# A change to a kernel

A Trainium2 kernel in Tile. Each change is traced through the code before it is run; then its result is given, and at the end why.

## The inputs

From the reference program:

~~~python
kernel_name = 'mk_gnn_preln_d1_gnn_r8_d8cb73'
_drawn_inputs = setup_inputs
def setup_inputs(seed: int=0):
    np.random.seed(seed)
    _w = jnp.asarray
    def _rec_inputs():
        import jax
        import jax.numpy as jnp
        _gk = jax.random.key(seed)
        x = -0.0001006 + 1 * jax.random.normal(jax.random.fold_in(_gk, 1), (12500, 48), jnp.float32)
        src = jax.random.randint(jax.random.fold_in(_gk, 2), (400000,), 0, 12500, jnp.int32)
        dst = jnp.minimum((12500 * jax.random.uniform(jax.random.fold_in(_gk, 3), (400000,)) ** 2.0).astype(jnp.int32), 99999)
        _o = jnp.argsort(dst, stable=True)
        src = src[_o]
        dst = dst[_o]
        edge_attr_32 = 0.000189758 + 1.00013 * jax.random.normal(jax.random.fold_in(_gk, 11), (400000, 32), jnp.float32)
        return (x, src, dst, edge_attr_32)
    x, src, dst, edge_attr_32 = _rec_inputs()
    def _L0_gnn_setup():
        import jax, jax.numpy as jnp
        import numpy as np
        N_NODES = 12500
        key = jax.random.key(seed)
        k1, k2, k3, k4, k5, k6 = jax.random.split(key, 6)
        node_dim, edge_dim, hidden = (48, 32, 128)
        E = 200000
        x = jax.random.normal(k1, (N_NODES, node_dim), dtype=jnp.float32)
        edge_index = jax.random.randint(k2, (2, E), 0, N_NODES, dtype=jnp.int64)
        edge_attr = jax.random.normal(k3, (E, edge_dim), dtype=jnp.float32)
        in_dim = 2 * node_dim + edge_dim
        s1 = 1.0 / np.sqrt(in_dim)
        s2 = 1.0 / np.sqrt(hidden)
        W1 = jax.random.uniform(k4, (in_dim, hidden), minval=-s1, maxval=s1, dtype=jnp.float32)
        b1 = jax.random.uniform(k5, (hidden,), minval=-s1, maxval=s1, dtype=jnp.float32)
        W2 = jax.random.uniform(k6, (hidden, node_dim), minval=-s2, maxval=s2, dtype=jnp.float32)
        b2 = jnp.zeros((node_dim,), dtype=jnp.float32)
        return {'x': x, 'edge_index': edge_index, 'edge_attr': edge_attr, 'W1': W1, 'b1': b1, 'W2': W2, 'b2': b2}
    _L0_gnn_all = _L0_gnn_setup()
    _L0_gnn_in = {k: v for k, v in _L0_gnn_all.items() if k in ('W1', 'b1', 'W2', 'b2')}
    del _L0_gnn_all
    return {'x': x, 'src': src, 'dst': dst, 'edge_attr_32': edge_attr_32, 'L0_gnn_W1': _L0_gnn_in['W1'], 'L0_gnn_b1': _L0_gnn_in['b1'], 'L0_gnn_W2': _L0_gnn_in['W2'], 'L0_gnn_b2': _L0_gnn_in['b2']}
def setup_inputs(seed=0):
    import zlib
    import numpy as np
    out = dict(_drawn_inputs(seed))
    spreads = {'L0_gnn_b2': (0.0, 0.1)}
    factors = {}
    for name, (base, spread) in spreads.items():
        noise = np.random.default_rng([zlib.crc32(name.encode()), seed]).standard_normal(out[name].shape)
        drawn = base * np.exp(spread * noise) if base else spread * noise
        out[name] = jnp.asarray(drawn.astype(out[name].dtype))
    for name, factor in factors.items():
        out[name] = (out[name] * factor).astype(out[name].dtype)
    return out
~~~

## The kernel

This version passes the check below. Parts that the changes do not touch are left out, as marked.

~~~python
from contextlib import ExitStack
import concourse.bass as bass
import concourse.tile as tile
from concourse import mybir
from concourse.masks import make_identity
from concourse._compat import with_exitstack
F32 = mybir.dt.float32
I32 = mybir.dt.int32
AF = mybir.ActivationFunctionType
ALU = mybir.AluOpType
AX = mybir.AxisListType
PSUM = bass.MemoryType.PSUM
DRAM = bass.MemoryType.DRAM
P = 128
N, D, DE, HID, E = 12500, 48, 32, 128, 400000
NR = 98
NPAD = P * NR
ROWS = 99 * P
NT = E // P
T = 8
CE = T * P
NCH = (NT + T - 1) // T
W = 80
GQ = 12
OFF = -(NCH - 3) % GQ
L = 1024
FAR = L - W
END_L = 4 * W
MID = FAR / 2
BLK = 512
STORE = 2
NOUT = NPAD + L
PIECES = 8
PIECE = NOUT // PIECES
FIRST = 8 * T
HALF = (W - 1) / 2
K = W + DE
I16 = mybir.dt.int16
U8 = mybir.dt.uint8
COLS = 1
ROWS0 = 1
END = NT // T
PARTS = (
    (True, 0, 24, 1), (True, 24, 18, 28), (True, 42, 12, 48),
    (False, 54, 28, 60), (False, 82, 32, 88),
)
PART = sum(n for _, _, n, _ in PARTS)
BASE = 120
RPART = 14
BT0 = 16512
SEG0 = 123424
SEG_SIZE = 8 * L
SEG, NEXT, SEG2 = 135, 136, 137
PLACE0 = 138
WIDTH = 140
SLOTS = (NCH + 2 + P - 1) // P
MOST = 32
def tiles_of(first, part):
    n = (END - first) * part // P
    return [first + (P * (j + 1) + part - 1) // part - 1 for j in range(n)]
BYCOLS = tiles_of(COLS, PART)
BYROWS = tiles_of(ROWS0, RPART)
EPS = 1e-5
G = 5
GTPI = 125
GNIT = NT // GTPI
GNACC = 4
def node_tables(nc, tc, keep, bt, x, ident, w1, b1, tab_a, tab_b, loads, most, check, rest):
    slices = [(0, 8), (8, 16), (24, 20), (44, 20), (64, 20), (84, 14)]
    ns = len(slices)
    x_v = x.rearrange("(p r) d -> p r d", p=P)
    tb_v = tab_b[:NPAD, :].rearrange("(p r) h -> p r h", p=P)
    ta_v = tab_a[:NPAD, :].rearrange("(p r) h -> p r h", p=P)
    with ExitStack() as es:
        node = es.enter_context(tc.tile_pool(name="node", bufs=3))
        ps_t = es.enter_context(tc.tile_pool(name="ps_t", bufs=3, space=PSUM))
        ps_n = es.enter_context(tc.tile_pool(name="ps_n", bufs=3, space=PSUM))
        ps_s = es.enter_context(tc.tile_pool(name="ps_s", bufs=1, space=PSUM))
        es.enter_context(tc.manual_schedule())
        eps = keep.tile([P, 1], F32, name="eps")
        nc.vector.memset(eps, EPS)
        wb = keep.tile([2 * D, 2, HID], F32, name="wb")
        wa = keep.tile([2 * D + 1, 2, HID], F32, name="wa")
        nc.vector.memset(wb, 0.0)
        nc.vector.memset(wa, 0.0)
        xs = []
        for j, (r0, rb) in enumerate(slices):
            t = keep.tile([P, rb, D], F32, name=f"xs{j}")
            nc.sync.dma_start(t, x_v[:, r0 : r0 + rb, :])
            xs.append(t)
        for k in range(2):
            nc.scalar.dma_start(wb[k * D : (k + 1) * D, k, :], w1[D : 2 * D, :])
        for k in range(2):
            nc.scalar.dma_start(wa[k * D : (k + 1) * D, k, :], w1[:D, :])
            nc.scalar.dma_start(wa[2 * D :, k, :], b1.rearrange("(o h) -> o h", o=1))
        first = keep.tile([P, 1], F32, name="first")
        nc.scalar.activation(first, eps, AF.Sqrt)
        hts = []
        for j, (r0, rb) in enumerate(slices):
            ht = keep.tile([2 * D + 1, rb // 2, P], F32, name=f"ht{j}")
            nc.gpsimd.memset(ht[2 * D :, :, :], 1.0)
            hts.append(ht)
        loads()
        each = ps_s.tile([P, 2, NR], F32, name="each")
        total, rstd = each[:, 0, :], each[:, 1, :]
        sqs = {}
        def centre(j):
            r0, rb = slices[j]
            h = xs[j]
            of = total[:, r0 : r0 + rb]
            nc.vector.tensor_reduce(of, h, AX.X, ALU.add)
            nc.vector.scalar_tensor_tensor(
                h, of.unsqueeze(2).to_broadcast([P, rb, D]), -1.0 / D, h,
                op0=ALU.mult, op1=ALU.add,
            )
            sqs[j] = node.tile([P, rb, D], F32, name="sq")
            nc.scalar.activation(sqs[j], h, AF.Square)
        def scale(j):
            r0, rb = slices[j]
            h = xs[j]
            of = rstd[:, r0 : r0 + rb]
            var = node.tile([P, rb], F32, name="var")
            nc.vector.tensor_reduce(var, sqs.pop(j), AX.X, ALU.add)
            std = node.tile([P, rb], F32, name="std")
            nc.scalar.activation(std, var, AF.Sqrt, bias=eps, scale=1.0 / D)
            nc.vector.reciprocal(of, std)
            nc.vector.tensor_mul(h, h, of.unsqueeze(2).to_broadcast([P, rb, D]))
        def turn(j):
            rb = slices[j][1]
            h = xs[j]
            for g in range(0, rb // 2, 4):
                n = min(4, rb // 2 - g)
                p_t = ps_t.tile([2 * D, 4, P], F32, name="p_t")
                for q in range(n):
                    nc.tensor.transpose(
                        p_t[:, q, :],
                        h[:, 2 * (g + q) : 2 * (g + q) + 2, :].rearrange("p r d -> p (r d)"),
                        ident,
                    )
                nc.scalar.activation(hts[j][: 2 * D, g : g + n, :], p_t[:, :n, :], AF.Relu)
        def table(j, wt, tv, dve):
            r0, rb = slices[j]
            rows = wt.shape[0]
            t = node.tile([P, rb, HID], F32, name="tab")
            for g in range(0, rb // 2, 2):
                n = min(2, rb // 2 - g)
                p_n = ps_n.tile([P, 2, 2 * HID], F32, name="p_n")
                for q in range(n):
                    nc.tensor.matmul(
                        p_n[:, q, :], hts[j][:rows, g + q, :],
                        wt.rearrange("k a h -> k (a h)"), start=True, stop=True,
                    )
                to = t[:, 2 * g : 2 * (g + n), :].rearrange("p r h -> p (r h)")
                of = p_n[:, :n, :].rearrange("p q h -> p (q h)")
                if dve and g % 4:
                    nc.vector.tensor_copy(to, of)
                else:
                    nc.scalar.copy(to, of)
            nc.sync.dma_start(tv[:, r0 : r0 + rb, :], t)
        def turned(j):
            r0, rb = slices[j]
            bt_v = bt.rearrange("h (p r) -> h p r", r=NR)
            for g in range(0, rb // 2, 4):
                n = min(4, rb // 2 - g)
                for k in range(2):
                    p_n = ps_n.tile([P, 2, 2 * HID], F32, name="p_n")
                    of = p_n.rearrange("h a b -> h (a b)")[:, : n * P]
                    nc.tensor.matmul(
                        of, wb[:, k, :],
                        hts[j][: 2 * D, g : g + n, :].rearrange("k q p -> k (q p)"),
                        start=True, stop=True,
                    )
                    r = r0 + 2 * g + k
                    to = bt_v[:, :, r : r + 2 * n - 1 : 2].rearrange("h p q -> h q p")
                    of = of.rearrange("h (q p) -> h q p", p=P)
                    if k:
                        nc.vector.tensor_copy(to, of)
                    else:
                        nc.scalar.copy(to, of)
        for i in range(ns + 3):
            if i < ns:
                centre(i)
            if 0 <= i - 1 < ns:
                scale(i - 1)
            if 0 <= i - 2 < ns:
                turn(i - 2)
            if i == ns + 1:
                most()
            if i == ns + 2:
                check()
            if 0 <= i - 3 < ns:
                table(i - 3, wb, tb_v, i >= ns)
        for j in range(ns):
            turned(j)
        for j in range(ns):
            table(j, wa, ta_v, True)
        rest()
def windows(nc, tc, gp, bt, ident, idx, x_t, tab_a, tab_b, dst, edge_t, w1, w2s, b2s, out_t):
    srci, rel, bw, wrow, last, degs = idx
    with ExitStack() as es:
        seg = es.enter_context(tc.tile_pool(name="segs", bufs=1))
        segs = [seg.tile([P, 2, L], F32, name=f"seg{k}") for k in range(2)]
        one = es.enter_context(tc.tile_pool(name="wone", bufs=1))
        ld = es.enter_context(tc.tile_pool(name="ld", bufs=3))
        gtp = es.enter_context(tc.tile_pool(name="gtp", bufs=3))
        wp = es.enter_context(tc.tile_pool(name="wp", bufs=3))
        ps_p = es.enter_context(tc.tile_pool(name="ps_p", bufs=2, space=PSUM))
        ps_g = es.enter_context(tc.tile_pool(name="ps_g", bufs=2, space=PSUM))
        ps_f = es.enter_context(tc.tile_pool(name="ps_f", bufs=1, space=PSUM))
        xp = es.enter_context(tc.tile_pool(name="xp", bufs=2))
        ps_w = es.enter_context(tc.tile_pool(name="ps_w", bufs=1, space=PSUM))
        wnum = ps_w.tile([P, W], F32, name="wnum")
        nc.vector.tensor_scalar_add(wnum, wrow, -HALF)
        bt8 = bt.bitcast(U8)
        for _, _, n, at in PARTS:
            nc.vector.tensor_scalar(
                last[:, :, at : at + n], last[:, :, at : at + n], 4, BT0,
                op0=ALU.mult, op1=ALU.add,
            )
        rows_at = slice(BASE, BASE + 1 + RPART)
# ... lines 221 to 238 left out
        for k in range(3):
            rhs = one.tile([P, HID], F32, name=f"rhs{k}")
# ... lines 241 to 245 left out
        def group(c):
            return divmod(c + OFF, GQ)
        def begin(g):
            return max(0, g * GQ - OFF)
        def numbers(c, at, n, engine):
            got = []
            for k in range(0, n, MOST):
                got += nc.values_load_multi_w_load_instructions(
                    last[c % P : c % P + 1, c // P, at + k : at + min(k + MOST, n)],
                    engines=[engine], min_val=0, max_val=1 << 23,
                    skip_runtime_bounds_check_because="numbers of nodes, and what is made of them",
                )[1]
            return got
        def node(n):
            return n.with_bounds(min_val=0, max_val=N - 1)
        def rows(c, nodes):
            for k, n in enumerate(nodes):
                e = (c - ROWS0) * RPART + k
                of = BYROWS[e // P]
                if of not in gss:
                    gss[of] = gtp.tile([P, HID], F32, name="gs")
                n = n.with_bounds(min_val=0, max_val=4 * HID * (N - 1))
                nc.sync.dma_start(
                    gss[of].bitcast(U8)[e % P : e % P + 1, :],
                    tab8[bass.ds(n, 4 * HID)].rearrange("(o h) -> o h", o=1),
                )
        regs = {}
        def load(c, part):
            dve, first, n, at = PARTS[part]
            n = max(0, min(n, len(BYCOLS) * P - ((c - COLS) * PART + first))) if c >= COLS else 0
            engine = mybir.EngineType.DVE if dve else mybir.EngineType.Activation
            if part == 0 and 2 <= c < NCH + 2:
                base, *nodes = numbers(c, at - 1, n + 1, engine)
                st[c - 2]["base"] = base
            else:
                nodes = numbers(c, at, n, engine) if n else []
            regs[c, part] = nodes
        def columns(c, part):
            dve, first, _, _ = PARTS[part]
            copy = nc.vector.tensor_copy if dve else nc.scalar.copy
            for k, at in enumerate(regs.pop((c, part), [])):
                j, e = divmod((c - COLS) * PART + first + k, P)
                of = BYCOLS[j]
                if of not in gts:
                    gts[of] = gtp.tile([HID, P], F32, name="gt")
                at = at.with_bounds(
                    min_val=BT0, max_val=BT0 + 4 * (N - 1), guaranteed_mod_val=0, out_of_modulus=4
                ) - BT0
                copy(gts[of][:, e : e + 1], bt8[:, bass.ds(at, 4)].bitcast(F32))
        def prepare(c):
            n = min(T, NT - c * T)
            at = c * CE
            m = max(0, min(RPART, len(BYROWS) * P - (c - ROWS0) * RPART)) if c >= ROWS0 else 0
            base, *nodes = numbers(c, BASE, 1 + m, mybir.EngineType.SP)
            rhs = rhss[c % 3]
            base = base.with_bounds(min_val=0, max_val=4 * HID * (N - 1))
            nc.sync.dma_start(
                rhs.bitcast(U8)[:W, :],
                taba8[bass.ds(base, 4 * HID * W)].rearrange("(w h) -> w h", w=W),
            )
            lhs = ld.tile([P, CE], F32, name="lhs")
            nc.sync.dma_start(lhs[W:K, : n * P], edge_t[:, at : at + n * P])
            row = ld.tile([W, CE], I16, name="row")
            nc.sync.dma_start(
                row[:, : n * P],
                dst[at : at + n * P].rearrange("(o e) -> o e", o=1).to_broadcast([W, n * P]),
            )
            st[c] = dict(n=n, rows=nodes)
            gb = gp.tile([P, T, HID], F32, name="gb")
            for t in range(n - (c in BYCOLS) - (c in BYROWS)):
                nc.gpsimd.indirect_dma_start(
                    out=gb[:, t, :], out_offset=None, in_=tab_b[:, :],
                    in_offset=bass.IndirectOffsetOnAxis(
                        ap=srci[:, c * T + t : c * T + t + 1], axis=0
                    ),
                )
            deg = degs[c % 3]
            nc.vector.tensor_scalar(
                lhs[:W, : n * P], row[:, : n * P], bw[:, c : c + 1], None,
                op0=ALU.is_equal, op1=ALU.add, accum_out=deg[:, :1],
            )
            load(c, 1)
            columns(c, 0)
            hot = wp.tile([P, T, W], F32, name="hot")
            nc.vector.tensor_tensor(
                hot[:, :n, :], wnum.unsqueeze(1).to_broadcast([P, n, W]),
                rel[:, c * T : c * T + n].unsqueeze(2).to_broadcast([P, n, W]), op=ALU.is_equal,
            )
            load(c, 2)
            st[c].update(rhs=rhs, lhs=lhs, gb=gb, deg=deg, hot=hot)
        def before(c):
            s = st[c]
            n = s["n"]
            pre = ps_p.tile([P, T, HID], F32, name="pre")
            for t in range(n):
                nc.tensor.matmul(
                    pre[:, t, :], s["lhs"][:K, t * P : (t + 1) * P], s["rhs"][:K, :],
                    start=True, stop=c not in BYCOLS or t < n - 1,
                )
            s["pre"], s["added"] = pre, n - (c in BYCOLS)
        def turned(c):
            if c in BYCOLS:
                s = st[c]
                nc.tensor.matmul(
                    s["pre"][:, s["n"] - 1, :], gts.pop(c), ident, start=False, stop=True
                )
        def hidden(c):
            s = st[c]
            n, m, pre = s["n"], s["added"], s["pre"]
            h = wp.tile([P, T, HID], F32, name="hid")
            g = m - (c in BYROWS)
            nc.vector.tensor_add(h[:, :g, :], pre[:, :g, :], s["gb"][:, :g, :])
            if g < m:
                nc.vector.tensor_add(h[:, g, :], pre[:, g, :], gss.pop(c))
            if m < n:
                nc.scalar.activation(h[:, m, :], pre[:, m, :], AF.Relu)
            nc.scalar.activation(h[:, :m, :], h[:, :m, :], AF.Relu)
            s["h"] = h
        def fold(c):
            s = st[c]
            n = s["n"]
            p_g = ps_g.tile([HID, 2, W], F32, name="p_g")
            for t in range(n):
                nc.tensor.matmul(
                    p_g[:, 0, :], s["h"][:, t, :], s["hot"][:, t, :], start=t == 0, stop=t == n - 1
                )
            nc.tensor.matmul(p_g[:, 1, :], s["deg"], ident[:W, :W], start=True, stop=True)
            s["p_g"] = p_g
        def add(c):
            s = st.pop(c)
            k = group(c)[0] % 2
            of = SEG0 + k * SEG_SIZE
            at = s["base"].with_bounds(
                min_val=of, max_val=of + 4 * FAR, guaranteed_mod_val=0, out_of_modulus=4
            ) - of
            to = segs[k].bitcast(U8)[:, :, bass.ds(at, 4 * W)].bitcast(F32)
            nc.vector.tensor_add(to, to, s["p_g"])
        xs = {}
        def segment_load(g):
            first, = numbers(begin(g), SEG, 1, mybir.EngineType.SP)
            xs[g] = xp.tile([D, L], F32, name="xseg")
            n = L if begin(g + 1) < NCH else END_L
            nc.sync.dma_start(xs[g][:, :n], x_t[:, bass.ds(node(first), n)])
        def segment_next(g):
            old, new = segs[g % 2], segs[(g + 1) % 2]
            if g > 0:
                for k in range(2):
                    nc.vector.memset(new[:, k, W:], 0.0)
            of, = numbers(begin(g), NEXT, 1, mybir.EngineType.DVE)
            nc.vector.tensor_copy(
                new[:, :, :W], old[:, :, bass.ds(of.with_bounds(min_val=0, max_val=FAR), W)]
            )
        def segment_sum(g, k, n):
            seg, s = segs[g % 2], slice(k * BLK, k * BLK + n)
            p_f = ps_f.tile([D, BLK], F32, name="p_f")
            nc.tensor.matmul(p_f[:, :n], w2s, seg[:, 0, s], start=True, stop=False)
            nc.tensor.matmul(p_f[:, :n], b2s[:1, :], seg[:1, 1, s], start=False, stop=True)
            nc.vector.tensor_add(xs[g][:, s], xs[g][:, s], p_f[:, :n])
        def segment_store(g, n):
            first, = numbers(begin(g), SEG, 1, mybir.EngineType.SP)
            nc.sync.dma_start(out_t[:, bass.ds(node(first), n)], xs.pop(g)[:, :n])
# ... lines 407 to 445 left out
def general(nc, tc, bt, ident, x_t, tab_a, tab_b, src_it, dst_it, dst, edge_t, w1, w2s, b2s,
            accs, out_t):
    with ExitStack() as es:
        one = es.enter_context(tc.tile_pool(name="gone", bufs=1))
        idxp = es.enter_context(tc.tile_pool(name="gidx", bufs=2))
        chp = es.enter_context(tc.tile_pool(name="gch", bufs=2))
        gp = es.enter_context(tc.tile_pool(name="gg", bufs=3))
        wp = es.enter_context(tc.tile_pool(name="gw", bufs=2))
        ps_p = es.enter_context(tc.tile_pool(name="g_p", bufs=2, space=PSUM))
        ps_g = es.enter_context(tc.tile_pool(name="g_g", bufs=1, space=PSUM))
        ps_m = es.enter_context(tc.tile_pool(name="g_m", bufs=1, space=PSUM))
        before = one.tile([P, P], F32, name="before")
# ... lines 458 to 464 left out
        spare = one.tile([P, 1], F32, name="spare")
        nc.gpsimd.iota(spare, pattern=[[0, 1]], base=NPAD, channel_multiplier=1,
                       allow_small_or_imprecise_dtypes=True)
        w1e = one.tile([DE, HID], F32, name="w1e")
        nc.scalar.dma_start(w1e, w1[2 * D :, :])
        zeros = one.tile([P, ROWS // P * D], F32, name="zeros")
# ... lines 471 to 473 left out
        with tc.For_i(0, GNIT, 1) as it:
            srci = idxp.tile([P, GTPI], I32, name="gsrci")
            nc.sync.dma_start(srci, src_it[bass.ds(it * P, P), :])
            dsti = idxp.tile([P, GTPI], I32, name="gdsti")
            nc.sync.dma_start(dsti, dst_it[bass.ds(it * P, P), :])
            to_spare = idxp.tile([P, GTPI], F32, name="to_spare")
            nc.vector.tensor_scalar(to_spare, dsti, -1.0, spare, op0=ALU.mult, op1=ALU.add)
            for g in range(GTPI // G):
                at = it * (GTPI * P) + g * G * P
                edges = chp.tile([DE, G * P], F32, name="gedges")
                nc.sync.dma_start(edges, edge_t[:, bass.ds(at, G * P)])
                rows = chp.tile([P, G, P], I32, name="grows")
# ... lines 486 to 490 left out
                ga = gp.tile([P, G, HID], F32, name="gga")
                gb = gp.tile([P, G, HID], F32, name="ggb")
# ... lines 493 to 500 left out
                same = wp.tile([P, G, P], F32, name="same")
# ... lines 502 to 505 left out
                again = wp.tile([P, G, P], F32, name="again")
                nc.vector.tensor_mul(again, same, before.unsqueeze(1).to_broadcast([P, G, P]))
                dup = wp.tile([P, G], F32, name="dup")
                nc.vector.tensor_reduce(dup, again, AX.X, ALU.max)
                nc.vector.tensor_mul(dup, dup, to_spare[:, cols])
                dest = wp.tile([P, G], I32, name="dest")
                nc.vector.tensor_tensor(dest, dup, dsti[:, cols], op=ALU.add)
                pre = ps_p.tile([P, G, HID], F32, name="gpre")
# ... lines 514 to 517 left out
                h = wp.tile([P, G, HID], F32, name="ghid")
# ... lines 519 to 521 left out
                p_g = ps_g.tile([HID, G, P], F32, name="gp_g")
                for t in range(G):
                    nc.tensor.matmul(p_g[:, t, :], h[:, t, :], same[:, t, :], start=True, stop=True)
                agg = wp.tile([HID, G, P], F32, name="gagg")
                nc.scalar.copy(agg, p_g)
                p_m = ps_m.tile([P, G, D], F32, name="gp_m")
# ... lines 528 to 530 left out
                msg = wp.tile([P, G, D], F32, name="gmsg")
# ... lines 532 to 539 left out
        with tc.tile_pool(name="gfin", bufs=1) as fin, tc.tile_pool(
            name="g_f", bufs=1, space=PSUM
        ) as ps_f:
            for r0 in range(0, NR, 14):
                s = slice(r0, r0 + 14)
                got = []
                for k in range(GNACC):
                    a = fin.tile([P, 14, D], F32, name=f"a{k}")
# ... lines 548 to 554 left out
                for r in range(14):
                    p_f = ps_f.tile([D, P], F32, name="p_f")
# ... lines 557 to 580 left out
):
    nc = tc.nc
    first = ctx.enter_context(tc.tile_pool(name="first", bufs=1))
    bt = first.tile([HID, NPAD], F32, name="bt")
    const = ctx.enter_context(tc.tile_pool(name="const", bufs=1))
    dram = ctx.enter_context(tc.tile_pool(name="dram", bufs=1, space=DRAM))
    tab_a = dram.tile([ROWS, HID], F32, name="tab_a")
    tab_b = dram.tile([NPAD, HID], F32, name="tab_b")
    accs = [dram.tile([ROWS, D], F32, name=f"acc{k}") for k in range(GNACC)]
    ident = const.tile([P, P], F32, name="ident")
    make_identity(nc, ident)
    w2s = const.tile([HID, D], F32, name="w2s")
    b2s = const.tile([P, D], F32, name="b2s")
    zrow = const.tile([P, HID], F32, name="zrow")
    nc.gpsimd.memset(zrow, 0.0)
    wrow = const.tile([P, W], F32, name="wrow")
    nc.gpsimd.iota(wrow, pattern=[[1, W]], base=0, channel_multiplier=0,
                   allow_small_or_imprecise_dtypes=True)
    wcol = const.tile([P, 1], F32, name="wcol")
    nc.gpsimd.iota(wcol, pattern=[[0, 1]], base=0, channel_multiplier=1,
                   allow_small_or_imprecise_dtypes=True)
    srci = const.tile([P, NT], I32, name="srci")
    rel = const.tile([P, NT], F32, name="rel")
    bw = const.tile([W, NCH], F32, name="bw")
    flag = const.tile([1, 1], I32, name="flag")
    last = const.tile([P, SLOTS, WIDTH], I32, name="last")
    degs = []
    for k in range(3):
        deg = const.tile([W, P], F32, name=f"deg{k}")
        nc.gpsimd.memset(deg, 0.0)
        degs.append(deg)
    gp = ctx.enter_context(tc.tile_pool(name="gp", bufs=6))
    with tc.tile_pool(name="keep", bufs=1) as keep, tc.tile_pool(
        name="ps_c", bufs=1, space=PSUM
    ) as ps_c:
        def loads():
            nc.sync.dma_start(dsts, dst_cols)
            nc.sync.dma_start(b0f, first_f.rearrange("(o c) -> o c", o=1).to_broadcast([P, NCH]))
            nc.sync.dma_start(far, places)
            nc.sync.dma_start(srci[:, :FIRST], src_cols[:, :FIRST])
            nc.sync.dma_start(last, src_last)
            nc.sync.dma_start(tab_a[NPAD:, :], zrow)
            nc.gpsimd.tensor_scalar_add(b0f, b0f, HALF)
            full = NT // T
            nc.gpsimd.tensor_tensor(
                rel[:, : full * T].rearrange("p (c t) -> p c t", t=T),
                dsts[:, : full * T].rearrange("p (c t) -> p c t", t=T),
                b0f[:, :full].unsqueeze(2).to_broadcast([P, full, T]), op=ALU.subtract,
            )
            if NT > full * T:
                nc.gpsimd.tensor_tensor(
                    rel[:, full * T :], dsts[:, full * T :],
                    b0f[:, full:].to_broadcast([P, NT - full * T]), op=ALU.subtract,
                )
            nc.gpsimd.tensor_tensor(dsts, rel, rel, op=ALU.mult)
            nc.gpsimd.tensor_tensor(off[:, :2, :], far[:, 1:3, :], far[:, :2, :], op=ALU.subtract)
            nc.gpsimd.tensor_tensor(off[:, 2, :], off[:, 0, :], off[:, 1, :], op=ALU.add)
            nc.gpsimd.tensor_tensor(off[:, 3, :], off[:, 0, :], far[:, 3, :], op=ALU.add)
            nc.gpsimd.tensor_scalar_add(off, off, -MID)
            nc.gpsimd.tensor_tensor(far, off, off, op=ALU.mult)
            spare = keep.tile([P, D], F32, name="spare")
            nc.gpsimd.indirect_dma_start(
                out=spare, out_offset=None, in_=x[:, :],
                in_offset=bass.IndirectOffsetOnAxis(ap=srci[:, :1], axis=0),
            )
        def rest():
            nc.sync.dma_start(w2s, w2)
            nc.sync.dma_start(b2s, b2.rearrange("(o d) -> o d", o=1).to_broadcast([P, D]))
            nc.sync.dma_start(srci[:, FIRST:], src_cols[:, FIRST:])
        furthest = keep.tile([P, 1], F32, name="furthest")
        widest = keep.tile([P, 1], F32, name="widest")
        far = keep.tile([P, 4, SLOTS], F32, name="far")
        off = keep.tile([P, 4, SLOTS], F32, name="off")
        def most():
            nc.vector.tensor_reduce(furthest, dsts, AX.X, ALU.max)
            nc.vector.tensor_reduce(
                widest, far.rearrange("p k c -> p (k c)"), AX.X, ALU.max
            )
            nc.vector.tensor_scalar(furthest, furthest, HALF * HALF, None, op0=ALU.is_gt)
            nc.vector.tensor_scalar(widest, widest, MID * MID, None, op0=ALU.is_gt)
            nc.vector.tensor_tensor(furthest, furthest, widest, op=ALU.max)
        def check():
            p_c = ps_c.tile([1, P], F32, name="p_c")
            nc.tensor.transpose(p_c, furthest, ident)
            out_of = keep.tile([1, 1], F32, name="out_of")
            nc.vector.tensor_reduce(out_of, p_c, AX.X, ALU.max)
            nc.vector.tensor_scalar(flag, out_of, 0.5, None, op0=ALU.is_gt)
            nc.vector.tensor_scalar_add(wcol, wcol, -HALF)
            nc.vector.tensor_scalar(bw, b0f[:W, :], wcol[:W, :], None, op0=ALU.add)
        dsts = keep.tile([P, NT], F32, name="dsts")
        b0f = keep.tile([P, NCH], F32, name="b0f")
        node_tables(nc, tc, keep, bt, x, ident, w1, b1, tab_a, tab_b, loads, most, check, rest)
    outside = nc.values_load(flag[:1, :1], min_val=0, max_val=1)
    with tc.If(outside == 0) as cmp:
        windows(nc, tc, gp, bt, ident, (srci, rel, bw, wrow, last, degs), x_t, tab_a, tab_b, dst16, edge_t,
                w1, w2s, b2s, out_t)
    with cmp.Else():
        general(nc, tc, bt, ident, x_t, tab_a, tab_b, src_it, dst_it, dst, edge_t, w1, w2s, b2s,
                accs, out_t)
def kernel(x, src, dst, edge_attr_32, L0_gnn_W1, L0_gnn_b1, L0_gnn_W2, L0_gnn_b2):
    import numpy as np
    import concourse.bacc as bacc
    from concourse.bass_utils import run_bass_kernel_spmd
    src, dst = np.asarray(src), np.asarray(dst)
    def by_lane(idx):
        a = idx.reshape(GNIT, GTPI, P).transpose(0, 2, 1)
        return np.ascontiguousarray(a).reshape(GNIT * P, GTPI)
    by_tile = src.reshape(NT, P)
    numbers = np.zeros((SLOTS * P, WIDTH), np.int32)
    first = dst[::CE]
    of = (np.arange(NCH) + OFF) // GQ
    seg = first[np.maximum(of * GQ - OFF, 0)]
    nxt = first[np.minimum(of * GQ - OFF + GQ, NCH - 1)]
    numbers[2 : NCH + 2, PARTS[0][3] - 1] = first
    numbers[2 : NCH + 2, SEG2] = seg
    numbers[2 : NCH + 2, PLACE0] = SEG0 + of % 2 * SEG_SIZE
    numbers[:NCH, BASE] = first
    numbers[:NCH, SEG] = seg
# ... lines 699 to 701 left out
    for _, k, n, at in PARTS:
        numbers[COLS : COLS + len(cols), at : at + n] = cols[:, k : k + n]
    in_rows = np.array(BYROWS) * T + T - 1 - np.isin(BYROWS, BYCOLS)
    rows = by_tile[in_rows].reshape(-1)
    rows = np.pad(rows, (0, -len(rows) % RPART)).reshape(-1, RPART)
    numbers[ROWS0 : ROWS0 + len(rows), BASE + 1 : BASE + 1 + RPART] = rows
    last = np.ascontiguousarray(numbers.reshape(SLOTS, P, WIDTH).transpose(1, 0, 2))
# ... lines 709 to 732 left out
    args = [
        nc.dram_tensor(f"in_{k}", a.shape, mybir.dt.from_np(a.dtype), kind="ExternalInput").ap()
        for k, a in arrays.items()
    ]
    args.append(nc.dram_tensor("out_x", (D, NOUT), F32, kind="ExternalOutput").ap())
# ... lines 738 to 742 left out
~~~

## The check

Each version is built for the chip and then run in the instruction-level simulator with its race detector on. The run must end, and the outputs must be finite and agree with the reference within bounds. A version can fail by a data race, a semaphore race, a deadlock, NaN or inf, wrong values, a read of memory that it has not written, or a refusal by the build. The simulator fills memory that was never written with NaN and refuses most reads of bytes that still belong to an earlier tile. Tile gives a tile its slot at its first write; tiles of one tag take their slots in the order in which the code first writes them, while other ready work may be reordered; a deadlock over slots is found when the kernel is built.

## Change 1, to the kernel above

~~~diff
--- before.py
+++ after.py
@@ -32,12 +32,15 @@
 NOUT = NPAD + L
 PIECES = 8
 PIECE = NOUT // PIECES
-FIRST = 8 * T
+XC = 5
+XD = 64
+XSLICES = ((0, 16), (16, 16), (32, 8))
+FIRST = 16 * T
 HALF = (W - 1) / 2
 K = W + DE
 I16 = mybir.dt.int16
 U8 = mybir.dt.uint8
-COLS = 1
+COLS = XC
 ROWS0 = 1
 END = NT // T
 PARTS = (
@@ -48,7 +51,7 @@
 BASE = 120
 RPART = 14
 BT0 = 16512
-SEG0 = 123424
+SEG0 = 134176
 SEG_SIZE = 8 * L
 SEG, NEXT, SEG2 = 135, 136, 137
 PLACE0 = 138
@@ -65,59 +68,78 @@
 GTPI = 125
 GNIT = NT // GTPI
 GNACC = 4
-def node_tables(nc, tc, keep, bt, x, ident, w1, b1, tab_a, tab_b, loads, most, check, rest):
+def node_tables(nc, tc, keep, bt, x, srci, src_cols, ident, w1, b1, wb, tab_a, tab_b, xh, loads,
+                most, check, rest):
     slices = [(0, 8), (8, 16), (24, 20), (44, 20), (64, 20), (84, 14)]
     ns = len(slices)
+    nx = len(XSLICES)
     x_v = x.rearrange("(p r) d -> p r d", p=P)
     tb_v = tab_b[:NPAD, :].rearrange("(p r) h -> p r h", p=P)
     ta_v = tab_a[:NPAD, :].rearrange("(p r) h -> p r h", p=P)
     with ExitStack() as es:
         node = es.enter_context(tc.tile_pool(name="node", bufs=3))
-        ps_t = es.enter_context(tc.tile_pool(name="ps_t", bufs=3, space=PSUM))
-        ps_n = es.enter_context(tc.tile_pool(name="ps_n", bufs=3, space=PSUM))
+        tabs = es.enter_context(tc.tile_pool(name="tabs", bufs=3))
+        ps_t = es.enter_context(tc.tile_pool(name="ps_t", bufs=2, space=PSUM))
+        ps_n = es.enter_context(tc.tile_pool(name="ps_n", bufs=2, space=PSUM))
         ps_s = es.enter_context(tc.tile_pool(name="ps_s", bufs=1, space=PSUM))
         es.enter_context(tc.manual_schedule())
+        nc.sync.dma_start(srci[:, :FIRST], src_cols[:, :FIRST])
         eps = keep.tile([P, 1], F32, name="eps")
         nc.vector.memset(eps, EPS)
-        wb = keep.tile([2 * D, 2, HID], F32, name="wb")
-        wa = keep.tile([2 * D + 1, 2, HID], F32, name="wa")
-        nc.vector.memset(wb, 0.0)
-        nc.vector.memset(wa, 0.0)
-        xs = []
+        wa = keep.tile([P, HID], F32, name="wa")
+        xs, sizes, at = [], [], []
         for j, (r0, rb) in enumerate(slices):
-            t = keep.tile([P, rb, D], F32, name=f"xs{j}")
-            nc.sync.dma_start(t, x_v[:, r0 : r0 + rb, :])
+            t = keep.tile([P, rb, XD], F32, name=f"xs{j}")
+            nc.sync.dma_start(t[:, :, :D], x_v[:, r0 : r0 + rb, :])
             xs.append(t)
-        for k in range(2):
-            nc.scalar.dma_start(wb[k * D : (k + 1) * D, k, :], w1[D : 2 * D, :])
-        for k in range(2):
-            nc.scalar.dma_start(wa[k * D : (k + 1) * D, k, :], w1[:D, :])
-            nc.scalar.dma_start(wa[2 * D :, k, :], b1.rearrange("(o h) -> o h", o=1))
+            sizes.append(rb)
+            at.append(r0)
+        for j, (t0, n) in enumerate(XSLICES):
+            t = keep.tile([P, n, XD], F32, name=f"xg{j}")
+            for k in range(n):
+                c, e = divmod(k, T)
+                to = c * T + 2 * (e % (T // 2)) + e // (T // 2)
+                nc.gpsimd.indirect_dma_start(
+                    out=t[:, to, :D], out_offset=None, in_=x[:, :],
+                    in_offset=bass.IndirectOffsetOnAxis(
+                        ap=srci[:, t0 + k : t0 + k + 1], axis=0
+                    ),
+                )
+            xs.append(t)
+            sizes.append(n)
+            at.append(NR + t0)
+        for t in xs:
+            nc.vector.memset(t[:, :, D:], 1.0)
+        for k in range(0, P, XD):
+            nc.scalar.dma_start(wb[k : k + D, :], w1[D : 2 * D, :])
+        for k in range(0, P, XD):
+            nc.scalar.dma_start(wa[k : k + D, :], w1[:D, :])
+            nc.scalar.dma_start(wa[k + D : k + D + 1, :], b1.rearrange("(o h) -> o h", o=1))
         first = keep.tile([P, 1], F32, name="first")
         nc.scalar.activation(first, eps, AF.Sqrt)
-        hts = []
-        for j, (r0, rb) in enumerate(slices):
-            ht = keep.tile([2 * D + 1, rb // 2, P], F32, name=f"ht{j}")
-            nc.gpsimd.memset(ht[2 * D :, :, :], 1.0)
-            hts.append(ht)
+        hts = [
+            keep.tile([P, rb // 2, P], F32, name=f"ht{j}") for j, (_, rb) in enumerate(slices)
+        ] + list(xh)
         loads()
-        each = ps_s.tile([P, 2, NR], F32, name="each")
+        each = ps_s.tile([P, 2, NR + XC * T], F32, name="each")
         total, rstd = each[:, 0, :], each[:, 1, :]
         sqs = {}
         def centre(j):
-            r0, rb = slices[j]
-            h = xs[j]
+            r0, rb = at[j], sizes[j]
+            h = xs[j][:, :, :D]
             of = total[:, r0 : r0 + rb]
             nc.vector.tensor_reduce(of, h, AX.X, ALU.add)
             nc.vector.scalar_tensor_tensor(
                 h, of.unsqueeze(2).to_broadcast([P, rb, D]), -1.0 / D, h,
                 op0=ALU.mult, op1=ALU.add,
             )
-            sqs[j] = node.tile([P, rb, D], F32, name="sq")
+            sqs[j] = hts[j].rearrange("p q e -> p (q e)")[:, : rb * D].rearrange(
+                "p (r d) -> p r d", d=D
+            )
             nc.scalar.activation(sqs[j], h, AF.Square)
         def scale(j):
-            r0, rb = slices[j]
-            h = xs[j]
+            r0, rb = at[j], sizes[j]
+            h = xs[j][:, :, :D]
             of = rstd[:, r0 : r0 + rb]
             var = node.tile([P, rb], F32, name="var")
             nc.vector.tensor_reduce(var, sqs.pop(j), AX.X, ALU.add)
@@ -126,76 +148,86 @@
             nc.vector.reciprocal(of, std)
             nc.vector.tensor_mul(h, h, of.unsqueeze(2).to_broadcast([P, rb, D]))
         def turn(j):
-            rb = slices[j][1]
+            rb = sizes[j]
             h = xs[j]
             for g in range(0, rb // 2, 4):
                 n = min(4, rb // 2 - g)
-                p_t = ps_t.tile([2 * D, 4, P], F32, name="p_t")
+                p_t = ps_t.tile([P, 4, P], F32, name="p_t")
                 for q in range(n):
                     nc.tensor.transpose(
                         p_t[:, q, :],
                         h[:, 2 * (g + q) : 2 * (g + q) + 2, :].rearrange("p r d -> p (r d)"),
                         ident,
                     )
-                nc.scalar.activation(hts[j][: 2 * D, g : g + n, :], p_t[:, :n, :], AF.Relu)
-        def table(j, wt, tv, dve):
+                nc.scalar.activation(hts[j][:, g : g + n, :], p_t[:, :n, :], AF.Relu)
+        def table(j, wt, rows, tv, dve):
             r0, rb = slices[j]
-            rows = wt.shape[0]
-            t = node.tile([P, rb, HID], F32, name="tab")
-            for g in range(0, rb // 2, 2):
-                n = min(2, rb // 2 - g)
-                p_n = ps_n.tile([P, 2, 2 * HID], F32, name="p_n")
+            t = tabs.tile([P, rb, HID], F32, name="tab")
+            t_v = t.rearrange("p (q k) h -> p k q h", k=2)
+            for g in range(0, rb // 2, 4):
+                n = min(4, rb // 2 - g)
+                p_n = ps_n.tile([P, 2, 4, HID], F32, name="p_n")
                 for q in range(n):
-                    nc.tensor.matmul(
-                        p_n[:, q, :], hts[j][:rows, g + q, :],
-                        wt.rearrange("k a h -> k (a h)"), start=True, stop=True,
-                    )
-                to = t[:, 2 * g : 2 * (g + n), :].rearrange("p r h -> p (r h)")
-                of = p_n[:, :n, :].rearrange("p q h -> p (q h)")
-                if dve and g % 4:
-                    nc.vector.tensor_copy(to, of)
-                else:
-                    nc.scalar.copy(to, of)
+                    for k in range(2):
+                        part = slice(k * XD, k * XD + rows)
+                        nc.tensor.matmul(
+                            p_n[:, k, q, :], hts[j][part, g + q, :], wt[part, :],
+                            start=True, stop=True,
+                        )
+                for k in range(2):
+                    if dve and k:
+                        nc.vector.tensor_copy(t_v[:, k, g : g + n, :], p_n[:, k, :n, :])
+                    else:
+                        nc.scalar.copy(t_v[:, k, g : g + n, :], p_n[:, k, :n, :])
             nc.sync.dma_start(tv[:, r0 : r0 + rb, :], t)
         def turned(j):
             r0, rb = slices[j]
             bt_v = bt.rearrange("h (p r) -> h p r", r=NR)
             for g in range(0, rb // 2, 4):
                 n = min(4, rb // 2 - g)
+                p_n = ps_n.tile([P, 2, 4, P], F32, name="p_n")
                 for k in range(2):
-                    p_n = ps_n.tile([P, 2, 2 * HID], F32, name="p_n")
-                    of = p_n.rearrange("h a b -> h (a b)")[:, : n * P]
+                    part = slice(k * XD, k * XD + D)
                     nc.tensor.matmul(
-                        of, wb[:, k, :],
-                        hts[j][: 2 * D, g : g + n, :].rearrange("k q p -> k (q p)"),
+                        p_n[:, k, :n, :].rearrange("h q p -> h (q p)"), wb[part, :],
+                        hts[j][part, g : g + n, :].rearrange("k q p -> k (q p)"),
                         start=True, stop=True,
                     )
+                for k in range(2):
                     r = r0 + 2 * g + k
                     to = bt_v[:, :, r : r + 2 * n - 1 : 2].rearrange("h p q -> h q p")
-                    of = of.rearrange("h (q p) -> h q p", p=P)
                     if k:
-                        nc.vector.tensor_copy(to, of)
+                        nc.vector.tensor_copy(to, p_n[:, k, :n, :])
                     else:
-                        nc.scalar.copy(to, of)
+                        nc.scalar.copy(to, p_n[:, k, :n, :])
         for i in range(ns + 3):
-            if i < ns:
+            if i <= ns:
                 centre(i)
-            if 0 <= i - 1 < ns:
+            if 0 <= i - 1 <= ns:
                 scale(i - 1)
-            if 0 <= i - 2 < ns:
+            if 0 <= i - 2 <= ns:
                 turn(i - 2)
             if i == ns + 1:
                 most()
             if i == ns + 2:
                 check()
             if 0 <= i - 3 < ns:
-                table(i - 3, wb, tb_v, i >= ns)
+                table(i - 3, wb, D, tb_v, i >= ns)
+        for j in range(ns):
+            table(j, wa, D + 1, ta_v, True)
+            if j == ns - 2:
+                centre(ns + 1)
+        scale(ns + 1)
+        turn(ns + 1)
         for j in range(ns):
             turned(j)
-        for j in range(ns):
-            table(j, wa, ta_v, True)
+            if j == ns - 2:
+                centre(ns + 2)
+        scale(ns + 2)
+        turn(ns + 2)
         rest()
-def windows(nc, tc, gp, bt, ident, idx, x_t, tab_a, tab_b, dst, edge_t, w1, w2s, b2s, out_t):
+def windows(nc, tc, gp, bt, ident, idx, xh, wb, x_t, tab_a, tab_b, dst, edge_t, w1, w2s, b2s,
+            out_t):
     srci, rel, bw, wrow, last, degs = idx
     with ExitStack() as es:
         seg = es.enter_context(tc.tile_pool(name="segs", bufs=1))
@@ -311,8 +343,8 @@
                 dst[at : at + n * P].rearrange("(o e) -> o e", o=1).to_broadcast([W, n * P]),
             )
             st[c] = dict(n=n, rows=nodes)
-            gb = gp.tile([P, T, HID], F32, name="gb")
-            for t in range(n - (c in BYCOLS) - (c in BYROWS)):
+            gb = gp.tile([P, T, HID], F32, name="gb") if c >= XC else None
+            for t in range(n - (c in BYCOLS) - (c in BYROWS) if c >= XC else 0):
                 nc.gpsimd.indirect_dma_start(
                     out=gb[:, t, :], out_offset=None, in_=tab_b[:, :],
                     in_offset=bass.IndirectOffsetOnAxis(
@@ -340,8 +372,16 @@
             for t in range(n):
                 nc.tensor.matmul(
                     pre[:, t, :], s["lhs"][:K, t * P : (t + 1) * P], s["rhs"][:K, :],
-                    start=True, stop=c not in BYCOLS or t < n - 1,
-                )
+                    start=True, stop=c >= XC and (c not in BYCOLS or t < n - 1),
+                )
+                if c < XC:
+                    j = max(k for k, (t0, _) in enumerate(XSLICES) if t0 <= c * T)
+                    k, q = divmod(t, T // 2)
+                    q += (c * T - XSLICES[j][0]) // 2
+                    part = slice(k * XD, k * XD + D)
+                    nc.tensor.matmul(
+                        pre[:, t, :], xh[j][part, q, :], wb[part, :], start=False, stop=True
+                    )
             s["pre"], s["added"] = pre, n - (c in BYCOLS)
         def turned(c):
             if c in BYCOLS:
@@ -353,6 +393,10 @@
             s = st[c]
             n, m, pre = s["n"], s["added"], s["pre"]
             h = wp.tile([P, T, HID], F32, name="hid")
+            s["h"] = h
+            if c < XC:
+                nc.scalar.activation(h[:, :n, :], pre[:, :n, :], AF.Relu)
+                return
             g = m - (c in BYROWS)
             nc.vector.tensor_add(h[:, :g, :], pre[:, :g, :], s["gb"][:, :g, :])
             if g < m:
@@ -360,7 +404,6 @@
             if m < n:
                 nc.scalar.activation(h[:, m, :], pre[:, m, :], AF.Relu)
             nc.scalar.activation(h[:, :m, :], h[:, :m, :], AF.Relu)
-            s["h"] = h
         def fold(c):
             s = st[c]
             n = s["n"]
@@ -609,40 +652,18 @@
         deg = const.tile([W, P], F32, name=f"deg{k}")
         nc.gpsimd.memset(deg, 0.0)
         degs.append(deg)
+    wb = const.tile([P, HID], F32, name="wb")
+    xh = [const.tile([P, n // 2, P], F32, name=f"xh{j}") for j, (_, n) in enumerate(XSLICES)]
     gp = ctx.enter_context(tc.tile_pool(name="gp", bufs=6))
     with tc.tile_pool(name="keep", bufs=1) as keep, tc.tile_pool(
         name="ps_c", bufs=1, space=PSUM
     ) as ps_c:
         def loads():
-            nc.sync.dma_start(dsts, dst_cols)
             nc.sync.dma_start(b0f, first_f.rearrange("(o c) -> o c", o=1).to_broadcast([P, NCH]))
+            nc.sync.dma_start(rel, dst_cols)
             nc.sync.dma_start(far, places)
-            nc.sync.dma_start(srci[:, :FIRST], src_cols[:, :FIRST])
             nc.sync.dma_start(last, src_last)
             nc.sync.dma_start(tab_a[NPAD:, :], zrow)
-            nc.gpsimd.tensor_scalar_add(b0f, b0f, HALF)
-            full = NT // T
-            nc.gpsimd.tensor_tensor(
-                rel[:, : full * T].rearrange("p (c t) -> p c t", t=T),
-                dsts[:, : full * T].rearrange("p (c t) -> p c t", t=T),
-                b0f[:, :full].unsqueeze(2).to_broadcast([P, full, T]), op=ALU.subtract,
-            )
-            if NT > full * T:
-                nc.gpsimd.tensor_tensor(
-                    rel[:, full * T :], dsts[:, full * T :],
-                    b0f[:, full:].to_broadcast([P, NT - full * T]), op=ALU.subtract,
-                )
-            nc.gpsimd.tensor_tensor(dsts, rel, rel, op=ALU.mult)
-            nc.gpsimd.tensor_tensor(off[:, :2, :], far[:, 1:3, :], far[:, :2, :], op=ALU.subtract)
-            nc.gpsimd.tensor_tensor(off[:, 2, :], off[:, 0, :], off[:, 1, :], op=ALU.add)
-            nc.gpsimd.tensor_tensor(off[:, 3, :], off[:, 0, :], far[:, 3, :], op=ALU.add)
-            nc.gpsimd.tensor_scalar_add(off, off, -MID)
-            nc.gpsimd.tensor_tensor(far, off, off, op=ALU.mult)
-            spare = keep.tile([P, D], F32, name="spare")
-            nc.gpsimd.indirect_dma_start(
-                out=spare, out_offset=None, in_=x[:, :],
-                in_offset=bass.IndirectOffsetOnAxis(ap=srci[:, :1], axis=0),
-            )
         def rest():
             nc.sync.dma_start(w2s, w2)
             nc.sync.dma_start(b2s, b2.rearrange("(o d) -> o d", o=1).to_broadcast([P, D]))
@@ -652,7 +673,27 @@
         far = keep.tile([P, 4, SLOTS], F32, name="far")
         off = keep.tile([P, 4, SLOTS], F32, name="off")
         def most():
-            nc.vector.tensor_reduce(furthest, dsts, AX.X, ALU.max)
+            nc.vector.tensor_scalar_add(b0f, b0f, HALF)
+            full = NT // T
+            nc.vector.tensor_tensor(
+                rel[:, : full * T].rearrange("p (c t) -> p c t", t=T),
+                rel[:, : full * T].rearrange("p (c t) -> p c t", t=T),
+                b0f[:, :full].unsqueeze(2).to_broadcast([P, full, T]), op=ALU.subtract,
+            )
+            if NT > full * T:
+                nc.vector.tensor_tensor(
+                    rel[:, full * T :], rel[:, full * T :],
+                    b0f[:, full:].to_broadcast([P, NT - full * T]), op=ALU.subtract,
+                )
+            nc.vector.tensor_reduce(ends[:, 0:1], rel, AX.X, ALU.max)
+            nc.vector.tensor_reduce(ends[:, 1:2], rel, AX.X, ALU.min)
+            nc.vector.tensor_tensor(ends, ends, ends, op=ALU.mult)
+            nc.vector.tensor_reduce(furthest, ends, AX.X, ALU.max)
+            nc.vector.tensor_tensor(off[:, :2, :], far[:, 1:3, :], far[:, :2, :], op=ALU.subtract)
+            nc.vector.tensor_tensor(off[:, 2, :], off[:, 0, :], off[:, 1, :], op=ALU.add)
+            nc.vector.tensor_tensor(off[:, 3, :], off[:, 0, :], far[:, 3, :], op=ALU.add)
+            nc.vector.tensor_scalar_add(off, off, -MID)
+            nc.vector.tensor_tensor(far, off, off, op=ALU.mult)
             nc.vector.tensor_reduce(
                 widest, far.rearrange("p k c -> p (k c)"), AX.X, ALU.max
             )
@@ -667,13 +708,14 @@
             nc.vector.tensor_scalar(flag, out_of, 0.5, None, op0=ALU.is_gt)
             nc.vector.tensor_scalar_add(wcol, wcol, -HALF)
             nc.vector.tensor_scalar(bw, b0f[:W, :], wcol[:W, :], None, op0=ALU.add)
-        dsts = keep.tile([P, NT], F32, name="dsts")
+        ends = keep.tile([P, 2], F32, name="ends")
         b0f = keep.tile([P, NCH], F32, name="b0f")
-        node_tables(nc, tc, keep, bt, x, ident, w1, b1, tab_a, tab_b, loads, most, check, rest)
+        node_tables(nc, tc, keep, bt, x, srci, src_cols, ident, w1, b1, wb, tab_a, tab_b, xh, loads,
+                    most, check, rest)
     outside = nc.values_load(flag[:1, :1], min_val=0, max_val=1)
     with tc.If(outside == 0) as cmp:
-        windows(nc, tc, gp, bt, ident, (srci, rel, bw, wrow, last, degs), x_t, tab_a, tab_b, dst16, edge_t,
-                w1, w2s, b2s, out_t)
+        windows(nc, tc, gp, bt, ident, (srci, rel, bw, wrow, last, degs), xh, wb, x_t, tab_a, tab_b, dst16,
+                edge_t, w1, w2s, b2s, out_t)
     with cmp.Else():
         general(nc, tc, bt, ident, x_t, tab_a, tab_b, src_it, dst_it, dst, edge_t, w1, w2s, b2s,
                 accs, out_t)
~~~

### Trace

1. Hunks in order.
- Constants: `XC = 5`, `XD = 64`, `XSLICES`, `FIRST` 64 to 128, `COLS` 1 to 5, `SEG0` 123424 to 134176; `ROWS0` stays 1.
- `node_tables` head: new pool `tabs`; `ps_t`, `ps_n` at 2 bufs; `xs` padded to 64 columns; gathered tiles `xg0..2`; `wb`, `wa` become [128,128] without memset; `hts` extended by `xh`; `each` widened to 138; squares go into `hts[j]`.
- `turn`, `table`, `turned`: operands at partitions 0 and 64; `p_n` becomes [P,2,4,128].
- Main loop: slices 6, 7, 8 are centred, scaled and turned; the A table now precedes `turned`.
- `windows`: no `gb` for c < 5; an extra matmul in `before`; an early return in `hidden`.
- Top: `wb`, `xh` in `const`; `dsts` removed; the `rel` arithmetic moves from GpSimd to VectorE in `most`; `ends` is new.

2. PSUM in the node phase. `ps_c` takes 1 bank. `p_t` is 4·128·4 = 2048 B, so 2 banks. `p_n` is 4096 B, 2 banks × 2 = 4. `each` is 2·138·4 = 1104 B, 1 bank. The total is 8 of 8. Both `p_n` shapes are 4096 B, since HID = P.

3. Row tiles. In `table`, k=0 uses partitions 0..47 (0..48 for `wa`) and writes `p_n[:, 0]`, bytes 0..2047. k=1 uses 64..111 (112) and writes bytes 2048..4095. The Trainium skill (PSUM — Partial Sum Buffer) states that different row tiles must not write one bank at once; here each has its own bank. Where `dve` is true, the ScalarE copy reads bank 0 and the VectorE copy reads bank 1. `turned` splits the same way, with at most 4·128 = 512 columns per matmul.

4. Row tiles in `before`. `pre` is [P,8,128], two banks: t=0..3 in the first, t=4..7 in the second. K = 112 is a full-height matmul. `divmod(t, 4)` gives k=0 for t<4 and k=1 for t≥4, so the partition-0 tile writes only bank 0 and the partition-64 tile only bank 1. Can the 48-row matmul overlap its 112-row neighbours in the same bank? Its rows 0..47 or 64..111 lie inside 0..111, so they share row groups. The Trainium skill (TensorE: Matmul & The Clock Gate) ties concurrency to differing row groups and has matmuls start and end in order. Whether the detector classes a 112-row and a 48-row matmul as different row tiles is not stated there, and that remains a residual risk.

5. Written-bits. For each t the `start=True` matmul clears the bank's bits and writes columns t·128 onward, and the `start=False` matmul follows directly and adds. The next t clears bits only, leaving data of finished groups. `stop` is False on the first matmul for c<5 and True on the second.

6. Index map. Gather: k=0 gives to=0; k=1 gives 2; k=4 gives 1; k=7 gives 7; k=9 (c=1, e=1) gives 10. Slot pair q holds slot 2q on partitions 0..63 and 2q+1 on 64..127 after the transpose. In `before`, c=0, t=1: k=0, q=1, slot 2, edge tile 1. For t=4: k=1, q=0, slot 1, tile 4. For c=3: j=1, q += (24−16)/2 = 4; t=7 gives k=1, q=7, slot 15, which is gather k=15, column 16+15 = 31 = 3·8+7. For c=4: j=2, offset 0, q ≤ 3 within `xh2` [P,4,P]. The map agrees. All columns are below 40 ≤ FIRST, loaded by the first DMA of `node_tables`.

7. First writers. `memset(t[:, :, D:], 1.0)` fills columns 48..63 of all nine tiles, so each transpose reads 128 written columns, and row 48 and row 112 of `hts` become relu(1) = 1 for the bias. `wa` rows 0..48 and 64..112 are loaded and exactly those are read; `wb` rows 0..47 and 64..111 likewise. The removed memsets therefore leave no unwritten read in the printed lines. The squares need rb·48 of rb·64 elements of `hts[j]`; `scale(j)` reads them before `turn(j)` overwrites them, by program order on one tile. `centre(7)` runs at j=4, and `centre(8)` at j=4 of the `turned` loop, each before its `scale`. The largest `each` index is 98+32+8 = 138.

8. `SEG0`. `const` gains `wb` 512 B and `xh` 4096+4096+2048 B, in sum 10752 B; 123424+10752 = 134176. `bt` stays first, so `BT0` holds. `segs` comes after `const` and `gp`, so the shift matches.

9. SBUF in the node phase, per partition. `SEG0` marks the end of `gp` at 134176 B. `keep`: `xs` 98·256 = 25088, `xg` 10240, `ht` 49·512 = 25088, `wa` 512, `b0f` 1564, small tiles about 400, roughly 62900. `tabs` 3·10240 = 30720; `node` 3·(80+80) = 480, somewhat more with padding. Sum: 134176+62900+30720+600 ≈ 228400, against 229376 B active (the Trainium skill, SBUF — State Buffer). In bytes, with 32 B padding: eps 32, wa 512, xs 25088, xg 10240, first 32, ht 25088, furthest 32, widest 32, far 64, off 64, ends 32, b0f 1568, out_of 32 = 62816; `node` 3·96·2 = 576; total 228288. That leaves about 1 KiB. The old version: 123424 + keep (wb, wa 2048, xs 18816, ht 25088, dsts 12500, b0f 1568, small about 500 = 60520) + node (11520+30720+576) ≈ 226760. The new one is about 1.5 KiB higher and below the limit. `windows` also rises by 10752 B: 134176 + segs 16384 + ld (12288+6144) + gtp 3072 + wp (7680+12288) + xp 8192 + `wone` a few KiB ≈ 203000, which fits.

10. `BYCOLS` and `BYROWS` for c<5. With PART = 114, COLS = 5: the first entry is 5+(128+113)//114−1 = 6. `BYROWS[0]` = 1+(128+13)//14−1 = 10. Neither set contains c<5, so the early return skips no `gts.pop` or `gss.pop`. The `gt` tiles of `gtp` keep their lifetimes, shifted. The host fills `numbers[COLS : COLS + len(cols)]` from the same constant; n = 385·114//128 = 342 tiles, 384 rows, ending at 389. Lines 221–238, 241–245, 407–445 and 699–701 are left out and are not guessed at.

11. `most`. `rel` is loaded with dst and reduced in place with identical input and output patterns. The larger of max² and min² equals the largest `rel`². `ends`, `off` and `far` are written before their reads, and all inputs start at partition 0. `bw` in `check` reads `b0f` after `+HALF`, since `most` runs at i=7 and `check` at i=8. The removed GpSimd block carried only Tile-made dependencies and the unused `spare`.

12. Slots. Each `tab`, `p_n`, `p_t`, `var` and `std` tile is consumed within the call that writes it, so two or three slots form no cycle. `hidden` for c<5 is one ScalarE read of `pre` after its matmuls.

13. Weighing. No certain fault appears. The riskiest new access is the `start=False` matmul of `xh[j][part, q, :]` into `pre[:, t, :]`; `k, q = divmod(t, T // 2)` with the matching `to` permutation keeps each half in its own bank and the values right. The narrow SBUF margin and the mixed-height matmuls are the residual risks. The forecast is a pass.

Verdict before the run: it passes the check (chance of passing: 66 in 100).

### Result

The version passed the check. It also gave the right result on a Trainium2 chip.

## Why change 1 passed

A near version failed with a data race:

~~~text
PsumBankConflict: PSUM bank conflict (core 0): PE WRITE(pre_1028) and the earlier PE WRITE(pre_1028) both use PSUM bank 0, partitions 0-31, and nothing orders them: the earlier instruction is PE instruction #296 and engine PE is only synchronized with PE instructions through #294. PSUM collision: two Tensor Engine matmuls from different row tiles (stationary operands at SBUF partitions 0 and 64, tiling mode 64x128) write the same PSUM bank quadrant (partitions 0-127 and 0-127) without ordering. The PE array runs different row tiles of one tiling mode concurrently; on trn2 this is NRT error 1004 (PSUM_COLLISION) at 4 or more fp32 columns per matmul and silently wrong sums at 1-2 columns.
[cut]
~~~

From that version to this one:

~~~diff
--- before.py
+++ after.py
@@ -98,6 +98,8 @@
             t = keep.tile([P, n, XD], F32, name=f"xg{j}")
             for k in range(n):
+                c, e = divmod(k, T)
+                to = c * T + 2 * (e % (T // 2)) + e // (T // 2)
                 nc.gpsimd.indirect_dma_start(
-                    out=t[:, k, :D], out_offset=None, in_=x[:, :],
+                    out=t[:, to, :D], out_offset=None, in_=x[:, :],
                     in_offset=bass.IndirectOffsetOnAxis(
                         ap=srci[:, t0 + k : t0 + k + 1], axis=0
@@ -374,7 +376,7 @@
                 )
                 if c < XC:
-                    tile_of = c * T + t
-                    j = max(k for k, (t0, _) in enumerate(XSLICES) if t0 <= tile_of)
-                    q, k = divmod(tile_of - XSLICES[j][0], 2)
+                    j = max(k for k, (t0, _) in enumerate(XSLICES) if t0 <= c * T)
+                    k, q = divmod(t, T // 2)
+                    q += (c * T - XSLICES[j][0]) // 2
                     part = slice(k * XD, k * XD + D)
                     nc.tensor.matmul(
~~~

The weak place is the added `start=False` matmul in `before`, whose stationary operand `xh[j][part, q, :]` starts at partition 0 or 64. The deciding rule stands in the message and in the Trainium skill (PSUM — Partial Sum Buffer), which agree: unordered writes from different row tiles of one tiling mode must not share a bank quadrant.

`pre` holds 8·128·4 = 4096 B per partition: t=0..3 in one bank, t=4..7 in the next. The near version had `q, k = divmod(tile_of - XSLICES[j][0], 2)`, so k alternated with t. Then t=0 (partition 0) and t=1 (partition 64) both wrote bank 0, likely the pair in the message: "stationary operands at SBUF partitions 0 and 64, tiling mode 64x128". The 112-row matmul issued between them did not count as ordering.

This version has `k, q = divmod(t, T // 2)`, so partition 0 writes only the first bank and partition 64 only the second. The gather line `to = c * T + 2 * (e % (T // 2)) + e // (T // 2)` keeps the values right: edge tile 1 goes to slot 2 (q=1, k=0), and tile 4 to slot 1 (q=0, k=1). No chip run of the near version is shown.

The trace in hindsight. Step 4 decided it, with step 6 confirming the index map; step 13 named the right access and line.

The pass settles the doubt of step 4: the checker accepts a 112-row and a 48-row matmul in one bank, and the chip run gave the right result. The build accepted the SBUF total of step 9, recounted as 228288 B; its 32 B padding and the placement after `SEG0` were assumed. Step 8 inferred the position of `segs` from pool order. Step 10 rested on left-out lines for the host's 384 rows and for the `gtp` lifetimes.

To carry over. When a change adds matmuls whose stationary operands start at different partitions, such as 0 and 64, map each one's output to its 2 KiB PSUM bank and check that two row tiles of one tiling mode never write one bank quadrant unordered, even with a taller matmul between them. Where the loop index is remapped for this, check that the producer's layout is permuted to match.
